# Four stacked attention layers with feed-forward and mixture-of-experts blocks

A Trainium2 kernel in raw Bass, and a series of changes to it. Each change is traced through the code, then its result is given.

The kernel runs four layers on one core from per-engine instruction lists (`A`, `V`, `G`, `P`, `SP`), each counted instruction raising its engine's semaphore and each consumer waiting on a (semaphore, value) token. `pipe` interleaves generators: each round it starts at most one and then steps every live one, and that fixes the order of each engine's list. In the last attention `build(n)` splits queries and keys into three bf16 parts, writes them to `d_pt` and stages them into one of three `sets`; `max_gen(n, h_)` computes row maxima and sends them through `d_mr` into `qs[48:51]`; `at_gen(n, h_)` does the scores, the exponential and the value product. The semaphores `s_pw`, `s_st`, `s_mw` and `s_mr` alternate by `n % 2` and are awaited at totals computed from `k_ = n // 2`. The dictionaries `setdone` and `scored` hold `P` tokens that keep restaging behind the last readers of a set and the last waiters on a semaphore.

## The inputs

The reference program's inputs, by name, type and shape:

~~~text
L0_attn_x: float32 [16, 256, 128]
L0_attn_norm_weight: float32 [128]
L0_attn_Wk: float32 [64, 128]
L0_attn_Wv: float32 [128, 128]
L0_attn_Wq: float32 [64, 128]
L0_attn_eta: float32 [64]
L0_attn_Wout: float32 [128, 128]
L0_ffn_W1: float32 [512, 128]
L0_ffn_b1: float32 [512]
L0_ffn_W2: float32 [128, 512]
L0_ffn_b2: float32 [128]
L1_attn_norm_g: float32 [128]
L1_attn_norm_b: float32 [128]
L1_attn_qw: float32 [128, 128]
L1_attn_kw: float32 [128, 128]
L1_attn_vw: float32 [128, 128]
L1_attn_ow: float32 [128, 128]
L1_attn_ob: float32 [128]
L1_attn_ffn_norm_g: float32 [128]
L1_attn_ffn_norm_b: float32 [128]
L1_attn_w1: float32 [256, 128]
L1_attn_b1: float32 [256]
L1_attn_w2: float32 [128, 256]
L1_attn_b2: float32 [128]
L1_ffn_gate_w: float32 [128, 4]
L1_ffn_gate_b: float32 [4]
L1_ffn_dp_w1: float32 [128, 64]
L1_ffn_dp_b1: float32 [64]
L1_ffn_dp_w2: float32 [64, 1]
L1_ffn_dp_b2: float32 [1]
L1_ffn_ew1: float32 [4, 128, 256]
L1_ffn_eb1: float32 [4, 256]
L1_ffn_ew2: float32 [4, 256, 128]
L1_ffn_eb2: float32 [4, 128]
L2_attn_mem_W: float32 [128, 128]
L2_attn_mem_b: float32 [128]
L2_attn_P: float32 [10, 128]
L2_attn_Wi: float32 [128, 128]
L2_attn_bi: float32 [128]
L2_attn_Wl1: float32 [128, 128]
L2_attn_bl1: float32 [128]
L2_attn_Wl2: float32 [128, 128]
L2_attn_bl2: float32 [128]
L2_attn_Wo: float32 [128, 128]
L2_attn_bo: float32 [128]
L2_attn_fgate: float32 [1]
L2_attn_lrate: float32 [1]
L2_attn_Wg: float32 [128, 256]
L2_attn_bg: float32 [128]
L2_attn_W1: float32 [512, 128]
L2_attn_b1: float32 [512]
L2_attn_W2: float32 [128, 512]
L2_attn_b2: float32 [128]
L2_attn_g1: float32 [128]
L2_attn_be1: float32 [128]
L2_attn_g2: float32 [128]
L2_attn_be2: float32 [128]
L2_attn_g3: float32 [128]
L2_attn_be3: float32 [128]
L2_ffn_gate: float32 [128, 8]
L2_ffn_W1: float32 [8, 128, 512]
L2_ffn_b1: float32 [8, 512]
L2_ffn_W2: float32 [8, 512, 128]
L2_ffn_b2: float32 [8, 128]
L2_ffn_Ws1: float32 [128, 512]
L2_ffn_bs1: float32 [512]
L2_ffn_Ws2: float32 [512, 128]
L2_ffn_bs2: float32 [128]
L3_attn_w_qkv: float32 [384, 128]
L3_attn_b_qkv: float32 [384]
L3_attn_w_out: float32 [128, 128]
L3_attn_b_out: float32 [128]
L3_ffn_w1: float32 [8, 128, 512]
L3_ffn_b1: float32 [8, 512]
L3_ffn_w2: float32 [8, 512, 128]
L3_ffn_b2: float32 [8, 128]
L3_ffn_gate_w: float32 [128, 8]
L3_ffn_gate_b: float32 [8]
~~~

## The kernel

This version passes the check below. Parts that the changes do not touch are left out, as marked.

~~~python
from contextlib import ExitStack
import numpy as np
import concourse.bass as bass
from concourse import mybir
ALU = mybir.AluOpType
ACT = mybir.ActivationFunctionType
F32 = mybir.dt.float32
I32 = mybir.dt.int32
BF16 = mybir.dt.bfloat16
AX = mybir.AxisListType.X
T = 4096
NB, S = 16, 256
TW = 512
NT = T // TW
C = 8
NC = S // C
EARLY = [
    ("wk", 128), ("wq", 128), ("wv", 128), ("wout", 128), ("f1", 512), ("f2", 512),
    ("q1", 128), ("k1", 128), ("v1", 128), ("o1", 128), ("w11", 256), ("w12", 256),
    ("gw1", 4), ("dw1", 64), ("dw2", 1),
]
WEIGHTS = [
# ... lines 23 to 26 left out
BIASES = [
# ... lines 28 to 35 left out
CONSTS = [
# ... lines 37 to 41 left out
ECONSTS = [("sel", 1024), ("dq", 256), ("dk", 256)]
def offsets(table):
    at, n = {}, 0
    for name, w in table:
        at[name] = (n, w)
        n += w
    return at, n
WAT, NW = offsets(WEIGHTS)
EAT, NE = offsets(EARLY + ECONSTS)
BAT, NBI = offsets(BIASES)
CAT, NCO = offsets(CONSTS)
def constants():
# ... lines 54 to 82 left out
    c["desc"] = np.tile(8.0 - np.arange(8), (128, 1))
    c["par"] = (p[:, None] // 64 == (p[None, :] // C) % 2)
    c["i40"] = np.tile(np.arange(40)[None, :], (128, 1))
    c["pcol"] = p[:, None]
    c["colr"] = np.tile(np.concatenate([(p // 8) % 4 == r for r in range(4)])[None, :], (128, 1))
    c["colr"] = np.tile(c["colr"], 1)
    return {n: np.asarray(a, np.float32) for n, a in c.items()}
class Eng:
    def __init__(self, sem):
        self.sem, self.n, self.items = sem, 0, []
    def __call__(self, fn, *waits):
        self.items.append((fn, flat(waits), True))
        self.n += 1
        return (self.sem, self.n)
    def chain(self, fn, *waits):
        return self(fn, (self.sem, self.n), *waits)
    def last(self):
        return (self.sem, self.n)
    def dma(self, fn, tok, *waits):
        self.items.append((lambda e: fn(e).then_inc(tok[0], 16), flat(waits), False))
    def play(self, eng):
        seen = {}
        for fn, waits, counted in self.items:
            for sem, v in waits:
                if v > seen.get(id(sem), 0):
                    eng.wait_ge(sem, v)
                    seen[id(sem)] = v
            r = fn(eng)
            if counted:
                r.then_inc(self.sem, 1)
def flat(waits):
    out = []
    for w in waits:
        if isinstance(w, list):
            out += flat(w)
        elif w is not None:
            out.append(w)
    return out
class Ring:
    def __init__(self, ids):
        self.idle = [(k, []) for k in ids]
        self.n = len(self.idle)
    def get(self):
        return self.idle.pop(0)
    def free(self, k, *toks):
        self.idle.append((k, list(toks)))
    def reset(self):
        assert len(self.idle) == self.n
        self.idle = [(k, []) for k, _ in sorted(self.idle)]
def pipe(gens, depth):
    gens = iter(gens)
    live = []
    while True:
        if len(live) < depth:
            g = next(gens, None)
            if g is not None:
                live.append(g)
        if not live:
            return
        for g in list(live):
            if next(g, 1) is not None:
                live.remove(g)
def program(nc, xT, early, wts, bia, con, m1, m2, m3, outT):
    with ExitStack() as ctx:
        def sb(name, shape, dt=F32):
            return ctx.enter_context(nc.sbuf_tensor(name, shape, dt))
        def sem(name):
            return ctx.enter_context(nc.semaphore(name))
        A, V, G, P, SP = (Eng(sem("s_" + n)) for n in ("act", "dve", "pool", "pe", "sp"))
        BIG = [sb(f"big{i}", [128, T]) for i in range(8)]
        WT = sb("wt", [128, NW])
        BI = sb("bi", [128, NBI])
        CO = sb("co", [128, NCO])
        MW = sb("mw", [128, 8192])
        TMP = sb("tmp", [128, 9, TW])
        SM = sb("sm", [128, 1100])
        PS = ctx.enter_context(nc.psum_tensor("ps", [128, 8, 512], F32))
        def W(n, a=0, b=None):
            if n in EAT:
                o, w = EAT[n]
                return MW[:, 2048 + o + a:2048 + o + (w if b is None else b)]
            o, w = WAT[n]
            return WT[:, o + a:o + (w if b is None else b)]
        def B(n, a=0, b=None):
            o, w = BAT[n]
            return BI[:, o + a:o + (w if b is None else b)]
        def K(n, a=0, b=None):
            if n in EAT:
                return W(n, a, b)
            o, w = CAT[n]
            return CO[:, o + a:o + (w if b is None else b)]
        smat = [0]
        def small(n):
            a = smat[0]
            smat[0] += n
            assert smat[0] <= 1100
            return SM[:, a:a + n]
        PB = Ring(range(8))
        TB = Ring(range(9))
        RST = small(32)
        RR = Ring(range(8))
        def mm(out, lhsT, rhs, start=True, stop=True):
            return lambda e: e.matmul(out, lhsT, rhs, start=start, stop=stop)
        def mms(*fs):
            def go(e):
                for f in fs:
                    r = f(e)
                return r
            return go
        def act(out, in_, f, scale=1.0, bias=None, **kw):
            if f == ACT.Copy:
                return lambda e: e.activation(out, in_, f, scale=scale, **kw)
            return lambda e: e.activation(out, in_, f, bias=K("zero")[0:out.shape[0], :] if bias is None else bias,
                                          scale=scale, **kw)
        def tt(out, a, b, op):
            return lambda e: e.tensor_tensor(out, a, b, op)
        def ts(out, a, s1, s2, op0, op1=None):
            if op1 is None:
                return lambda e: e.tensor_scalar(out, a, s1, None, op0)
            return lambda e: e.tensor_scalar(out, a, s1, s2, op0, op1)
        def stt(out, a, s, b, op0, op1):
            return lambda e: e.scalar_tensor_tensor(out=out, in0=a, scalar=s, in1=b, op0=op0, op1=op1)
        def ttr(out, a, b, acc):
            return lambda e: e.tensor_tensor_reduce(out, a, b, 1.0, 0.0, ALU.mult, ALU.add, acc)
        def red(out, a, op=ALU.add):
            return lambda e: e.tensor_reduce(out, a, AX, op)
        def rcp(out, a):
            return lambda e: e.reciprocal(out, a)
        def tr(out, a):
            n = a.shape[0]
            return lambda e: e.transpose(out, a, K("ident")[0:n, 0:n])
        def cp(out, a):
            return lambda e: e.tensor_copy(out, a)
        MU, AD, SU, MX, MN = ALU.mult, ALU.add, ALU.subtract, ALU.max, ALU.min
        def bar():
            toks = [e.last() for e in (A, V, G, P)]
            for e in (A, V, G, P):
                e.items.append((lambda eng: None, toks, False))
            for r in (PB, TB, RR):
                r.reset()
            return toks
        def sl(t):
            return slice(t * TW, (t + 1) * TW)
        s_x, s_w, s_c, s_m1, s_m2, s_m3 = (sem(n) for n in ("d_x", "d_w", "d_c", "d_m1", "d_m2", "d_m3"))
        X = BIG[1]
# ... lines 228 to 235 left out
        def rstd_gen(sq, k, eps, mean, res, floor=None, n=TW):
            nb = (n + 127) // 128
            m = min(n, 128)
            b, w = PB.get()
            p = P(mms(*[mm(PS[0:m, b, j:j + 1], TMP[:, k, 128 * j:128 * j + m], K("mean" if mean else "one", 0, 1))
                        for j in range(nb)]), sq, w)
            yield
            kr, w = RR.get()
            r = RST[0:m, 4 * kr:4 * kr + nb]
            a = A(act(r, PS[0:m, b, 0:nb], ACT.Sqrt, bias=None if eps is None else eps[0:m]), p, w)
            yield
            v = V(ts(r, r, floor or 0.0, None, MX), a)
# ... lines 248 to 255 left out
        def ln_gen(src, dst, t, eps=None, gb=None, rms=False, wait=()):
            s = sl(t)
            if not rms:
# ... lines 259 to 263 left out
                x = dst
            else:
                v = None
                x = src
# ... lines 268 to 271 left out
            res = []
            yield from rstd_gen(a, k, K("eps5") if eps is None else eps, True, res)
            b, p = res[0]
            if gb is None:
                v = V(tt(dst[:, s], x[:, s], PS[:, b, :], MU), p, v)
            else:
                v = V(stt(dst[:, s], x[:, s], gb[0], PS[:, b, :], MU, MU), p, v)
            PB.free(b, v)
            if gb is not None and len(gb) == 2:
                yield
                A(act(dst[:, s], dst[:, s], ACT.Identity, bias=gb[1]), v)
        def lin_gen(t, dst, w, src, f, bias=None, scale=1.0):
            b, wt = PB.get()
            p = P(mm(PS[:, b, :], w, src[:, sl(t)]), wt)
            yield
            a = A(act(dst[:, sl(t)], PS[:, b, :], f, bias=bias, scale=scale), p)
            PB.free(b, a)
# ... lines 289 to 346 left out
        RND = 12582912.0
# ... lines 348 to 354 left out
        def fin0(t):
            def f(b, p):
                V(stt(X[:, sl(t)], PS[:, b, :], B("f2b"), X[:, sl(t)], AD, AD), p)
                return V.chain(tt(X[:, sl(t)], X[:, sl(t)], XN[:, sl(t)], AD))
            return f
# ... lines 360 to 362 left out
        def cv(buf, c, r=slice(0, 128)):
            return buf[r, 128 * c:128 * c + 128]
        U = BIG[7]
        Mst = U[:, 0:1024].rearrange("p (a d) -> p a d", a=8)
        Mun = U[:, 1024:2048].rearrange("p (a d) -> p a d", a=8)
        EKBL = U[:, 2048:3072].rearrange("p (a h f) -> p a h f", a=8, h=2)
        RT = [U[:, 3072:3776].rearrange("p (j x) -> p j x", j=8), TMP[:, 0:2, :].rearrange("p a n -> p (a n)")[:, 0:704]
              .rearrange("p (j x) -> p j x", j=8)]
        EXP = TMP[:, 2:4, :].rearrange("p a n -> p (a n)")[:, 0:704].rearrange("p (j x) -> p j x", j=8)
# ... lines 372 to 377 left out
        SC = [TMP[:, 6 + i, :] for i in range(2)]
# ... lines 379 to 381 left out
        KEM = [XN[:, 256 * i:256 * i + 256].rearrange("p (k n) -> p k n", k=2) for i in range(2)]
        def sv(i):
            o = SC[i]
            return dict(ek=o[:, 0:64], kap=o[:, 64:65], eb=o[:, 65:66], vs=o[:, 66:67], c=o[:, 67:68],
                        G=o[:, 68:92], e1=o[:, 92:172], rep=o[:, 172:252], B=o[:, 252:260], F=o[:, 260:268],
                        x=o[:, 268:356], t8=o[:, 356:364], kapn=o[:, 364:365], nB=o[:, 365:373],
                        K3=o[:, 373:400], C2=o[:, 400:424], d8=o[:, 424:432], u8=o[:, 432:440])
# ... lines 389 to 412 left out
        def outer(a, n, b, m):
            return (a.rearrange("p (x y) -> p x y", y=1).broadcast_to((128, n, m)),
                    b.rearrange("p (x y) -> p x y", x=1).broadcast_to((128, n, m)))
        def prep(c):
# ... lines 417 to 430 left out
            yield
            vv = V(tt(grm.rearrange("p (k b s) -> p k b s", k=3, b=NB),
                      PS[:, 0, 0:384].rearrange("p (k b s) -> p k b s", k=3, b=NB),
                      K("hid").rearrange("p (k b s) -> p k b s", k=1, s=1).broadcast_to((128, 3, NB, C)), MU), p1)
            prep.b[0] = [vv]
            yield
            for k_, buf in ((0, KB), (1, EK)):
                G.chain(tt(KEM[i][:, k_, :], cv(buf, c), K("par"), MU), old)
            yield
            a1 = A(act(vch[i], PS[:, 1, 0:128], ACT.Copy), p2, old)
# ... lines 441 to 444 left out
            v = V(red(s["G"].rearrange("p (k s) -> p k s", k=3),
                      grm.rearrange("p (k b s) -> p k s b", k=3, b=NB)), vv, old)
            gk, gg, gv = s["G"][:, 0:8], s["G"][:, 8:16], s["G"][:, 16:24]
            g = G(tt(s["c"], s["eb"], s["vs"], MU), a2)
# ... lines 449 to 523 left out
        for c in range(NC):
            i = c % 2
            s = sv(i)
            ahead = prep(c + 1) if c + 1 < NC else iter(())
            rdy = prep.ready[c]
            crep, vrep, vvr = s["rep"][:, 0:8], s["rep"][:, 8:16], s["rep"][:, 16:80]
            K3 = s["K3"].rearrange("p (t x) -> p t x", x=3)
            C2 = s["C2"].rearrange("p (t x) -> p t x", x=3)
            ps4 = PS[:, 4, 0:256].rearrange("p (k n) -> p k n", k=2)
            msrc = Mst if c == 0 else Mun
            for half in range(2):
                p = P(mms(*[mm(ps4[:, :, 16 * a_:16 * a_ + 16], msrc[:, a_, :], KEM[i][:, :, 16 * a_:16 * a_ + 16])
# ... lines 536 to 542 left out
            v = V(tt(km, mst, s["kap"], MU), rdy, V.last())
            v = V(tt(mk.rearrange("p (b s) -> p b s", b=NB), PS[:, 6, 0:128].rearrange("p (b s) -> p b s", b=NB),
                     K("hid").rearrange("p (b s) -> p b s", s=1).broadcast_to((128, NB, C)), MU), p1)
            vk = V.chain(red(pv, mk.rearrange("p (b s) -> p s b", b=NB)))
            vg = V(ttr(mk2, PS[:, 6, 128:256], K("ident"), g0), p2)
            v = V(ts(tmp8, vrep, km, None, MU), vk)
# ... lines 549 to 585 left out
            for t in range(C):
                w_ = Wst[:, t:t + 1]
                last = t == C - 1
                m = 1 if last else 3
                vX = V(stt(Xv[:, 0:m], C2[:, t, 0:m], w_, C1v[:, 0:m], MU, AD), aw, vC)
                if not last:
# ... lines 592 to 602 left out
                vA = V(stt(Av, Yv[:, 0:1], 1e-5, qst, MU, AD), vY, vq)
                m = 1 if t + 1 == C - 1 else 3
                vC = V(ts(C1v[:, 0:m], K3[:, t + 1, 0:m], dt3[:, t + 1, 10:11], None, MU), vd, vX)
                if m == 3:
# ... lines 607 to 643 left out
        def mo_gen(b_):
# ... lines 645 to 647 left out
            p = P(mm(PS[:, b, 0:256], Mst[h, b_ // 2, :],
                     Q[h, :].rearrange("p (c b j) -> p b c j", b=NB, c=NC)[:, b_]), w)
            yield
            k, w = TB.get()
# ... lines 652 to 658 left out
            v = V(tt(BIG[0][:, c0].rearrange("p (c j) -> p c j", c=NC),
                     X[:, :].rearrange("p (c b j) -> p b c j", b=NB, c=NC)[:, b_],
                     PS[:, b, 0:256].rearrange("p (c j) -> p c j", c=NC), AD), p)
            PB.free(b, v)
        pipe((mo_gen(b_) for b_ in range(NB)), 4)
        bar()
        X = BIG[0]
        XG, XA, QF, KF, YF = BIG[2], BIG[3], BIG[4], BIG[5], BIG[6]
        XN = BIG[1]
# ... lines 668 to 674 left out
        def group_norm(src, dst, g_, b_):
            for n in range(NB):
                V.chain(lambda e, n=n: e.bn_stats(bst, src[:, n * S:(n + 1) * S]))
                V.chain(lambda e, n=n: e.bn_aggr(agg, bst))
# ... lines 679 to 690 left out
            v = V.last()
            for n in range(NB):
                c0 = slice(n * S, (n + 1) * S)
                if n % 2:
                    A(act(dst[:, c0], src[:, c0], ACT.Identity, scale=gsc[:, n:n + 1], bias=gsc[:, 16 + n:17 + n]), v)
                else:
                    V(ts(dst[:, c0], src[:, c0], gsc[:, n:n + 1], gsc[:, 16 + n:17 + n], MU, AD), v)
            bar()
# ... lines 699 to 717 left out
        AB = BIG[7]
        KM = [AB[:, 1024 * i:1024 * i + 1024].rearrange("p (r n) -> p r n", r=4) for i in range(2)]
        VM = [AB[:, 2048 + 1024 * i:3072 + 1024 * i].rearrange("p (a r n) -> p a r n", a=2, r=4) for i in range(2)]
        KT_ = [BIG[6][:, 256 * i:256 * i + 256].rearrange("p (a n) -> p a n", a=2) for i in range(2)]
        VTK = [BIG[6][:, 512 + 256 * i:768 + 256 * i].rearrange("p (a n) -> p a n", a=2) for i in range(2)]
        SBD = [BIG[6][:, 1024 + 128 * i:1152 + 128 * i] for i in range(2)]
        YT = [BIG[6][:, 1280 + 256 * i:1536 + 256 * i] for i in range(2)]
# ... lines 725 to 727 left out
        def ret_gen(n):
# ... lines 729 to 755 left out
            for g_ in range(4):
# ... lines 757 to 771 left out
                for h in range(2):
# ... lines 773 to 775 left out
                    for r in range(4):
                        fs.append(mm(o, VM[i][:, h, r, r32], S1[ks][:, h, r, :], start=(h == 0 and r == 0), stop=(r == 3)))
                py = P(mms(*fs), done, gg, vsb, wy)
                sring.free(ks, py)
# ... lines 780 to 788 left out
            setfree[i] = [v, p, py]
        pipe((ret_gen(n) for n in range(NB)), 2)
        bar()
        group_norm(XA, XG, B("fg1"), B("fb1"))
        def fin1(t):
            def f(b, p):
                v = V(stt(X[:, sl(t)], PS[:, b, :], B("b12"), X[:, sl(t)], AD, AD), p)
                return V.chain(tt(X[:, sl(t)], X[:, sl(t)], XA[:, sl(t)], AD))
            return f
# ... lines 798 to 800 left out
        R = [BIG[7][:, 256 * i:256 * i + 256] for i in range(8)]
        def r3(ap, n):
            return ap[:, 0:32 * n].rearrange("p (b e) -> p b e", e=n)
        def bc(ap, n):
            return ap.rearrange("p (b e) -> p b e", e=1).broadcast_to((128, 32, n))
        def logits(wt, n, bias, dst):
            p = P(mms(*[mm(PS[:, 0, n * k:n * k + n], XN[:, 128 * k:128 * k + 128], wt) for k in range(32)]))
            if bias is None:
                V.chain(cp(dst[:, 0:32 * n], PS[:, 0, 0:32 * n]), p)
            else:
                V.chain(tt(r3(dst, n), r3(PS[:, 0, :], n),
                           bias.rearrange("p (b e) -> p b e", b=1).broadcast_to((128, 32, n)), AD), p)
        def softmax8(lg, n, tmp):
            m, z = small(32), small(32)
            V.chain(red(m, r3(lg, n), MX))
            V.chain(tt(r3(lg, n), r3(lg, n), bc(m, n), SU))
            a = A(act(lg[:, 0:32 * n], lg[:, 0:32 * n], ACT.Exp), V.last())
            V.chain(red(z, r3(lg, n)), a)
            V.chain(rcp(z, z))
            V.chain(tt(r3(lg, n), r3(lg, n), bc(z, n), MU))
# ... lines 821 to 830 left out
                def fin(bo, p):
                    v = V(stt(TMP[:, kb, :], PS[:, bo, :], b2(e_), TMP[:, kb, :], AD, MU), p, a0)
                    v2 = V.chain(tt(X[:, sl(t)], X[:, sl(t)], TMP[:, kb, :], AD))
                    TB.free(kb, v2)
                    return v
# ... lines 836 to 894 left out
        def xt_gen(k, dst):
            b, w = PB.get()
            p = P(mms(*[tr(PS[:, b, 128 * j:128 * j + 128], XN[:, 128 * (k + j):128 * (k + j) + 128])
                        for j in range(4)]), w)
            yield
            a = A(act(dst[:, 128 * k:128 * k + 512], PS[:, b, :], ACT.Copy), p)
            PB.free(b, a)
        pipe((xt_gen(4 * k, XT) for k in range(8)), 2)
        bar()
        d_idx = nc.dram_tensor("d_idx", (4096,), mybir.dt.uint32).ap()
        d_xt = nc.dram_tensor("d_xt", (4096, 136), F32).ap()
        d_acc = nc.dram_tensor("d_acc", (4096, 128), F32).ap()
        d_xs = nc.dram_tensor("d_xs", (5120, 128), F32).ap()
        d_ys = nc.dram_tensor("d_ys", (5120, 128), F32).ap()
# ... lines 909 to 913 left out
        IX = small(32).bitcast(mybir.dt.uint32)
        def views(a, n, b, m):
            return (a[:, 0:n].rearrange("p (x y) -> p x y", y=1).broadcast_to((128, n, m)),
                    b.rearrange("p (x y) -> p x y", x=1).broadcast_to((128, n, m)))
# ... lines 918 to 923 left out
        def b32(ap):
            return ap.rearrange("p (b e) -> p b e", b=1).broadcast_to((128, 32, 8))
# ... lines 926 to 934 left out
        def prefix(m, out, tmp):
            p = P(mms(mm(PS[:, 0, 0:256], K("lt"), m), mm(PS[:, 0, 256:512], K("one"), m)), V.last())
            V.chain(cp(tmp, PS[:, 0, 256:512]), p)
            x, y = tmp, out
            for sh in (1, 2, 4, 8, 16):
                V.chain(cp(y[:, 0:8 * sh], x[:, 0:8 * sh]))
                V.chain(tt(y[:, 8 * sh:256], x[:, 8 * sh:256], x[:, 0:256 - 8 * sh], AD))
                x, y = y, x
            V.chain(tt(x, x, PS[:, 0, 256:512], SU))
            V.chain(tt(out, x, PS[:, 0, 0:256], AD))
# ... lines 945 to 961 left out
        OH = BIG[4][:, :].bitcast(BF16).rearrange("p (x n) -> p x n", n=32)
        OL = BIG[5][:, :].bitcast(BF16).rearrange("p (x v n) -> p x v n", v=2, n=16)
        V.chain(tt(OH, *views(ph, 256, K("i40", 0, 32), 32), ALU.is_equal))
        LO = BIG[6][:, 0:2048].bitcast(BF16).rearrange("p (x n) -> p x n", n=16)
# ... lines 966 to 975 left out
        IDX = BIG[6][:, 2048:2048 + 32].bitcast(mybir.dt.uint32).rearrange("p (h l) -> p h l", h=2)
# ... lines 977 to 1006 left out
        def gx(e_):
            return BIG[3][:, 544 * e_:544 * e_ + 544] if e_ < 7 else BIG[7][:, 0:544]
        def experts2():
            YO = [BIG[5][:, 512 * i:512 * i + 512] for i in range(8)]
            def gen(e_):
# ... lines 1012 to 1049 left out
                PB.free(bo, v)
                before = (s_s[e_ - 1], 64) if e_ else (s_z, 64)
                for q in range(4):
                    c = 4 * e_ + q
# ... lines 1054 to 1067 left out
        XP = DG[0:32, 0:2048].rearrange("p (b d) -> p b d", b=16)
# ... lines 1069 to 1076 left out
        SCL = 128 ** -0.5
        def win_gen(k):
            half = k % 2
            nk = 160 if half else 128
            q0 = 128 * k
            b, w = PB.get()
# ... lines 1083 to 1085 left out
            sc_ = TMP[:, kt, 0:nk]
            v = V(stt(sc_, PS[:, b, 0:nk], SCL, K("band") if half else K("band0"), MU, AD), p, w)
            PB.free(b, v)
            v = V.chain(red(wm[:, k:k + 1], sc_, MX))
# ... lines 1090 to 1118 left out
        def kn_gen(src, dst, n0, n):
            k, w = TB.get()
            a = A(act(TMP[:, k, 0:n], src[:, n0:n0 + n], ACT.Square), w)
            yield
            res = []
            yield from rstd_gen(a, k, None, False, res, 1e-12, n)
            b, p = res[0]
            v = V(tt(dst[:, n0:n0 + n], src[:, n0:n0 + n], PS[:, b, 0:n], MU), p)
            PB.free(b, v)
# ... lines 1128 to 1134 left out
        DF = DG
# ... lines 1136 to 1169 left out
        PB = Ring(range(7))
        def gr_gen(k, n, h2, df):
# ... lines 1172 to 1180 left out
            last = n != 128
            p = P(mm(PS[:, 7, 0:128], TMP[0:n, kt, 0:128], TMP[0:n, kt, 128:256], start=(k == 0 and not last), stop=last), a)
            TB.free(kt, p)
        pipe([gr_gen(k, 128, H2, DF) for k in range(32)] + [gr_gen(0, 10, ph2, pdf)], 3)
# ... lines 1185 to 1192 left out
        PB = Ring(range(8))
        TB = Ring(range(8))
        MO = KN
# ... lines 1196 to 1225 left out
        TB = Ring(range(9))
# ... lines 1227 to 1229 left out
        def fin2(t):
            def f(b, p):
                return V(stt(H1[:, sl(t)], PS[:, b, :], B("b22"), X2[:, sl(t)], AD, AD), p)
            return f
# ... lines 1234 to 1239 left out
        def fin2s(t):
            def f(b, p):
                v = V(stt(X[:, sl(t)], PS[:, b, :], B("bs2"), X[:, sl(t)], AD, AD), p)
                return V.chain(tt(X[:, sl(t)], X[:, sl(t)], H1[:, sl(t)], AD))
            return f
# ... lines 1245 to 1252 left out
        XU = BIG[5]
# ... lines 1254 to 1265 left out
        SCR = BIG[7][:, 3072:4096]
# ... lines 1267 to 1269 left out
        EXI, IXP = SCR[:, 600:640].bitcast(I32), IX
# ... lines 1271 to 1305 left out
        XSA, XSB = BIG[6], BIG[7][:, 2048:3072]
        xs3 = d_xs.rearrange("(i p) d -> p i d", p=128)
        ys3 = d_ys.rearrange("(i p) d -> p i d", p=128)
        def tile(i):
            return XSA[:, 128 * i:128 * i + 128] if i < 32 else XSB[:, 128 * (i - 32):128 * (i - 31)]
        for g_ in range(5):
            sbv = (XSA[:, 1024 * g_:1024 * g_ + 1024] if g_ < 4 else XSB).rearrange("p (i d) -> p i d", i=8)
            SP.dma(lambda e, g_=g_, sbv=sbv: e.dma_start(sbv, xs3[:, 8 * g_:8 * g_ + 8, :]), (s_lx[g_], 16), (s_sx, 512))
        QF, KF, VF, CF = BIG[2], BIG[3], BIG[4], BIG[5]
# ... lines 1315 to 1317 left out
        def v3_gen(k):
            b, w = PB.get()
            p = P(mms(*[mm(PS[:, b, 128 * j:128 * j + 128], XN[:, 128 * (k + j):128 * (k + j) + 128], W("qkv", 256, 384))
                        for j in range(4)]), w)
            yield
            v = V(tt(VF3[:, k:k + 4, :], PS[:, b, :].rearrange("p (b d) -> p b d", b=4),
                     B("bv3").rearrange("p (b d) -> p b d", b=1).broadcast_to((128, 4, 128)), AD), p)
            PB.free(b, v)
        pipe((v3_gen(4 * k) for k in range(8)), 2)
        bar()
        def e3_gen(i):
# ... lines 1329 to 1334 left out
            def first(e, k=k, b=b):
                x = e.value_load(EXI[0:1, i:i + 1], min_val=0, max_val=7)
                return e.matmul(PS[:, b, :], TMP[:, k, 0:128], MW[:, bass.ds(x * 512, 512)], start=True, stop=True)
# ... lines 1338 to 1345 left out
            for j in range(4):
                if j % 4 == 3:
                    v = V(ts(TMP[:, k, 384:512], PS[:, b, 384:512], b1t[:, i, 3:4], 0.0, AD, MX), p, a)
                else:
                    a = A(act(TMP[:, k, 128 * j:128 * j + 128], PS[:, b, 128 * j:128 * j + 128], ACT.Relu,
                              bias=b1t[:, i, j:j + 1]), p)
            PB.free(b, a, v)
            yield
            b, w = PB.get()
            def second(e, k=k, b=b):
                x = e.value_load(EXI[0:1, i:i + 1], min_val=0, max_val=7)
                e.matmul(PS[:, b, 0:128], ohT[:, i:i + 1].broadcast_to((128, 128)), W("b2r"), start=True, stop=False)
                for j in range(4):
                    r = e.matmul(PS[:, b, 0:128], TMP[:, k, 128 * j:128 * j + 128],
                                 MW[:, bass.ds(x * 512 + (4096 + 128 * j), 128)], start=False, stop=(j == 3))
                return r
            p = P(second, a, v, w)
            TB.free(k, p)
            yield
            v = V(cp(tile(i), PS[:, b, 0:128]), p)
            PB.free(b, v)
            if i % 8 == 7:
                g_ = i // 8
                sbv = (XSA[:, 1024 * g_:1024 * g_ + 1024] if g_ < 4 else XSB).rearrange("p (i d) -> p i d", i=8)
                SP.dma(lambda e: e.dma_start(ys3[:, 8 * g_:8 * g_ + 8, :], sbv), (s_wy, 16 * g_ + 16), v)
        pipe((e3_gen(i) for i in range(40)), 4)
        for e_ in (A, V, G, P):
            e_.items.append((lambda eng: None, [(s_wy, 80)], False))
        bar()
        YG = BIG[1][:, :].rearrange("p (b d) -> p b d", b=32)
        def y3_gather(k):
            G.dma(lambda e: e.indirect_dma_start(
                YG[:, k, :], None, d_ys, bass.IndirectOffsetOnAxis(ap=IXP[:, k:k + 1], axis=0)), (s_gy, 0), (s_wy, 80))
        EN = CF
        esum = small(8)
        def en_gen(t):
            k, w = TB.get()
            a = A(act(TMP[:, k, :], QF[:, sl(t)], ACT.Square), w)
            yield
            b, w = PB.get()
            p = P(mm(PS[:, b, :], K("s8"), TMP[:, k, :]), a, w)
            TB.free(k, p)
            yield
            a = A(act(EN[:, sl(t)], PS[:, b, :], ACT.Sqrt, accum_out=esum[:, t:t + 1]), p)
            PB.free(b, a)
        pipe((en_gen(t) for t in range(NT)), 3)
        bar()
        et = small(2)
        V(red(et[:, 0:1], esum))
        p = P(mm(PS[:, 0, 0:1], K("one"), et[:, 0:1]), V.last())
        V(ts(et[:, 1:2], PS[:, 0, 0:1], 0.1 / (128.0 * T), None, MU), p)
        V.chain(ts(EN[:, :], EN[:, :], et[:, 1:2], None, ALU.is_gt))
        V.chain(tt(KF[:, :], KF[:, :], EN[:, :], MU))
        bar()
        ISQ = float(np.float32(1.0) / np.sqrt(np.float32(8.0)))
        def half(buf, i):
            return buf[:, 2048 * i:2048 * i + 2048].bitcast(BF16).rearrange("p (h n) -> p h n", h=16)
        sets = [(half(MW, 0), half(MW, 1)), (half(MW, 2), half(MW, 3)), (half(BIG[5], 0), half(BIG[5], 1))]
        PTT = [BIG[6][:, 512 * i:512 * i + 512].rearrange("p (a n) -> p a n", a=2) for i in range(8)]
        AT = BIG[7]
        PQ = [[AT[:, 768 * i + 384 * j:768 * i + 384 * j + 384].bitcast(BF16).rearrange("p (a n) -> p a n", a=3)
               for j in range(2)] for i in range(2)]
        V9 = [AT[:, 1536 + 288 * i:1824 + 288 * i].rearrange("p (a h d) -> p a h d", a=2, d=9) for i in range(2)]
        RES = AT[:, 2112:2368]
        M3 = [AT[:, 2368 + 128 * i:2496 + 128 * i].bitcast(BF16) for i in range(2)]
        MXB = [AT[:, 2624 + 48 * i:2672 + 48 * i].bitcast(BF16).rearrange("p (a k h) -> p a k h", a=2, h=16)
               for i in range(2)]
        MX_ = [AT[:, 2720 + 32 * i:2752 + 32 * i].rearrange("p (a h) -> p a h", a=2) for i in range(2)]
        MXR = AT[:, 2784:2816].rearrange("p (a h) -> p a h", a=2)
        IDB = AT[:, 2816:2880].bitcast(BF16)
        ZR = [AT[:, 2880 + 32 * i:2912 + 32 * i].rearrange("p (a h) -> p a h", a=2) for i in range(2)]
        d_pt = nc.dram_tensor("d_pt", (NB, 2, 3, 128, 256), BF16).ap()
        d_mr = nc.dram_tensor("d_mr", (NB, 48, 256), BF16).ap()
        s_pw, s_st, s_mw, s_mr = ([sem(f"d_{n_}{i}") for i in range(2)] for n_ in ("pw", "st", "mw", "mr"))
        V(cp(IDB, K("ident")))
        for q_, k_ in sets:
            V(lambda e, k_=k_: e.memset(k_[32:64], 1.0))
        for i in range(2):
            V(lambda e, i=i: e.memset(V9[i], 1.0))
        bar()
        ptr = Ring(range(8))
        v9free, setdone, maxtok, scored, bld = [[], []], {}, {}, {}, {}
        QROW = (0, 0, 0, 1, 1, 2)
        KROW = (0, 1, 2, 0, 1, 0)
        def build(n):
            i, st_ = n % 2, sets[n % 3]
            c0 = n * S
            k_ = n // 2
            for j, src in ((0, QF), (1, KF)):
                x_ = src[:, c0:c0 + S]
                pq = PQ[i][j]
                G.chain(cp(pq[:, 0, :], x_), *([(s_pw[i], 32 * k_)] if k_ else []))
                G.chain(tt(RES, x_, pq[:, 0, :], SU))
                G.chain(cp(pq[:, 1, :], RES))
                G.chain(tt(RES, RES, pq[:, 1, :], SU))
                g = G.chain(cp(pq[:, 2, :], RES))
                SP.dma(lambda e, j=j, pq=pq: e.dma_start(d_pt[n, j].rearrange("a p n -> p a n"), pq), (s_pw[i], 0), g)
            for j, rows in ((0, QROW), (1, KROW)):
                for t, part in enumerate(rows):
                    SP.dma(lambda e, j=j, t=t, part=part: e.dma_start(
                        st_[j][8 * t:8 * t + 8], d_pt[n, j, part].rearrange("(h d) n -> d h n", d=8)),
                        (s_st[i], 0), (s_pw[i], 32 * k_ + 32), setdone[n - 3] if n > 2 else None,
                        scored[n - 2] if n > 1 else None)
            bld[n] = (s_st[i], 192 * k_ + 192)
        def max_gen(n, h_):
            i = n % 2
            qs, ks = sets[n % 3]
            b, w = PB.get()
            p = P(mms(*[mm(PS[:, b, 256 * a_:256 * a_ + 256], qs[0:48, h_, 128 * a_:128 * a_ + 128], ks[0:48, h_, :])
                        for a_ in range(2)]), bld[n], w)
            if h_ == 15:
                scored[n] = p
            yield
            v = V(red(MX_[i][:, :, h_], PS[:, b, :].rearrange("p (h n) -> p h n", h=2), MX), p)
            PB.free(b, v)
            if h_ < 15:
                return
            yield
            V.chain(ts(MX_[i], MX_[i], -1.0, None, MU))
            V.chain(cp(MXB[i][:, :, 0, :], MX_[i]), maxtok.get(n - 2))
            V.chain(tt(MXR, MX_[i], MXB[i][:, :, 0, :], SU))
            V.chain(cp(MXB[i][:, :, 1, :], MXR))
            V.chain(tt(MXR, MXR, MXB[i][:, :, 1, :], SU))
            v = V.chain(cp(MXB[i][:, :, 2, :], MXR))
            b, w = PB.get()
            p = P(mms(*[mm(PS[0:48, b, 128 * a_:128 * a_ + 128], MXB[i][:, a_].rearrange("p k h -> p (k h)"), IDB)
                        for a_ in range(2)]), v, w)
            yield
            k_ = n // 2
            v = V(cp(M3[i][0:48, :], PS[0:48, b, 0:256]), p, *([(s_mw[i], 16 * k_)] if k_ else []))
            PB.free(b, v)
            maxtok[n] = p
            SP.dma(lambda e: e.dma_start(d_mr[n], M3[i][0:48, :]), (s_mw[i], 0), v)
            SP.dma(lambda e: e.dma_start(qs[48:51].rearrange("p h n -> p (h n)"),
                                         d_mr[n].rearrange("(k h) n -> k (h n)", k=3)),
                   (s_mr[i], 0), (s_mw[i], 16 * k_ + 16), setdone[n - 2] if n > 1 else None)
        def at_gen(n, h_):
            i = n % 2
            c0 = n * S
            qs, ks = sets[n % 3]
            if h_ == 0:
                y3_gather(2 * n)
                y3_gather(2 * n + 1)
                g = G(cp(V9[i][:, :, :, 0:8], VF3[:, 2 * n:2 * n + 2, :].rearrange("p a (h d) -> p a h d", d=8)), v9free[i])
                con_[n] = (g,) + PB.get()
            if h_ == 3 and n + 2 < NB:
                build(n + 2)
            g, bo, wo = con_[n]
            b, w = PB.get()
            p = P(mms(*[mm(PS[:, b, 256 * jh:256 * jh + 256], ks[0:51, h_, 128 * jh:128 * jh + 128], qs[0:51, h_, :])
                        for jh in range(2)]), (s_mr[i], 16 * (n // 2) + 16), w)
            yield
            kt, wt = ptr.get()
            a = A(act(PTT[kt], PS[:, b, :].rearrange("p (a n) -> p a n", a=2), ACT.Exp, scale=ISQ), p, wt)
            PB.free(b, a)
            yield
            py = P(mms(*[mm(PS[:, bo, 144 * ih + 9 * h_:144 * ih + 9 * h_ + 9], PTT[kt][:, jh, 128 * ih:128 * ih + 128],
                            V9[i][:, jh, h_, :], start=(jh == 0), stop=(jh == 1)) for ih in range(2) for jh in range(2)]),
                   a, g, wo)
            ptr.free(kt, py)
            if h_ < 15:
                return
            v9free[i] = [py]
            setdone[n] = py
            yield
            c9 = PS[:, bo, 0:288].rearrange("p (a h d) -> p a h d", a=2, d=9)
            v = V(rcp(ZR[i], c9[:, :, :, 8]), py)
            k, w = TB.get()
            c8 = TMP[:, k, 0:256].rearrange("p (a h d) -> p a h d", a=2, d=8)
            v = V.chain(tt(c8, c9[:, :, :, 0:8],
                           ZR[i].rearrange("p a (h d) -> p a h d", d=1).broadcast_to((128, 2, 16, 8)), MU), w)
            yield
            p = P(mms(*[tr(PS[:, bo, 128 * a_:128 * a_ + 128], TMP[:, k, 128 * a_:128 * a_ + 128]) for a_ in range(2)]), v)
            yield
            a = A(act(TMP[:, k, 256:512], PS[:, bo, 0:256], ACT.Copy), p)
            yield
            p = P(mm(PS[:, bo, 0:256], W("w3o"), TMP[:, k, 256:512]), a)
            TB.free(k, p)
            yield
            v = V(stt(X[:, c0:c0 + S], PS[:, bo, 0:256], B("bo3"), X[:, c0:c0 + S], AD, AD), p)
            PB.free(bo, v)
        con_ = {}
        build(0)
        build(1)
        def order():
            for n in range(NB):
                for h_ in range(16):
                    yield at_gen(n, h_)
                    if n + 1 < NB and h_ < 8:
                        yield max_gen(n + 1, 2 * h_)
                        yield max_gen(n + 1, 2 * h_ + 1)
        pipe((max_gen(0, h_) for h_ in range(16)), 6)
        pipe(order(), 6)
        bar()
        for k in range(8):
            b, w = PB.get()
            p = P(mms(*[tr(PS[:, b, 128 * q:128 * q + 128], YG[:, 4 * k + q, :]) for q in range(4)]), w, (s_gy, 512))
            v = V(tt(X[:, 512 * k:512 * k + 512], X[:, 512 * k:512 * k + 512], PS[:, b, :], AD), p)
            PB.free(b, v)
        done = bar()
        s_o = sem("d_o")
        SP.dma(lambda e: e.dma_start(outT, X[:, :]), (s_o, 16), done)
        SP.items.append((lambda eng: None, [(s_o, 16)], False))
        block = ctx.enter_context(nc.Block())
        @block.sync
        def _(e):
            SP.play(e)
        @block.scalar
        def _(e):
            A.play(e)
        @block.vector
        def _(e):
            V.play(e)
        @block.gpsimd
        def _(e):
            G.play(e)
        @block.tensor
        def _(e):
            P.play(e)
def kernel(**inp):
    import concourse.bacc as bacc
    from concourse.bass_utils import run_bass_kernel_spmd as run
    f = {k: np.asarray(v) for k, v in inp.items()}
    def pad(a):
        out = np.zeros((128, a.shape[1]), np.float32)
        out[:a.shape[0]] = a
        return out
    def blocks(a):
        n = a.shape[0] // 128
        return a.reshape(n, 128, a.shape[1]).transpose(1, 0, 2).reshape(128, -1)
    def col(a):
        return a.reshape(-1, 128).T
    def row(a):
        return np.broadcast_to(a.reshape(1, -1), (128, a.size))
    L0, L1, L2, L3 = "L0_attn_", "L1_attn_", "L2_attn_", "L3_attn_"
    w = dict(
        wk=np.concatenate([f[L0 + "Wk"].T] * 2, 1), wq=np.concatenate([f[L0 + "Wq"].T] * 2, 1), wv=f[L0 + "Wv"].T,
        wout=f[L0 + "Wout"].T, f1=f["L0_ffn_W1"].T, f2=blocks(f["L0_ffn_W2"].T),
        q1=f[L1 + "qw"].T, k1=f[L1 + "kw"].T, v1=f[L1 + "vw"].T, o1=f[L1 + "ow"].T, w11=f[L1 + "w1"].T,
        w12=blocks(f[L1 + "w2"].T), gw1=f["L1_ffn_gate_w"], dw1=f["L1_ffn_dp_w1"], dw2=pad(f["L1_ffn_dp_w2"]),
        wi=f[L2 + "Wi"].T, wl1=f[L2 + "Wl1"].T, wl2=f[L2 + "Wl2"].T, memT=f[L2 + "mem_W"].T, wo2=f[L2 + "Wo"].T,
        wg=blocks(f[L2 + "Wg"].T), w21=f[L2 + "W1"].T, w22=blocks(f[L2 + "W2"].T), gw2=f["L2_ffn_gate"],
        ws1=f["L2_ffn_Ws1"], ws2=blocks(f["L2_ffn_Ws2"]), pT=f[L2 + "P"].T,
        qkv=f[L3 + "w_qkv"].T, w3o=f[L3 + "w_out"].T, gw3=f["L3_ffn_gate_w"],
        b2r=pad(f["L3_ffn_b2"]))
    b = dict(
        nw=col(f[L0 + "norm_weight"]), eta=np.concatenate([f[L0 + "eta"]] * 2).reshape(128, 1),
        f1b=col(f["L0_ffn_b1"]), f2b=col(f["L0_ffn_b2"]),
        g1=col(f[L1 + "norm_g"]), b1n=col(f[L1 + "norm_b"]), ob1=col(f[L1 + "ob"]), fg1=col(f[L1 + "ffn_norm_g"]),
        fb1=col(f[L1 + "ffn_norm_b"]), b11=col(f[L1 + "b1"]), b12=col(f[L1 + "b2"]),
        gb1=row(f["L1_ffn_gate_b"]), db1=pad(f["L1_ffn_dp_b1"].reshape(-1, 1)), db2=row(f["L1_ffn_dp_b2"]),
        eb1=col(f["L1_ffn_eb1"].reshape(-1)), eb2=col(f["L1_ffn_eb2"].reshape(-1)),
        memb=col(f[L2 + "mem_b"]), bi=col(f[L2 + "bi"]), bl1=col(f[L2 + "bl1"]), bl2=col(f[L2 + "bl2"]),
        bo2=col(f[L2 + "bo"]), fgate=row(f[L2 + "fgate"]), lrate=row(f[L2 + "lrate"]), bg=col(f[L2 + "bg"]),
        b21=col(f[L2 + "b1"]), b22=col(f[L2 + "b2"]), g21=col(f[L2 + "g1"]), be21=col(f[L2 + "be1"]),
        g22=col(f[L2 + "g2"]), be22=col(f[L2 + "be2"]), g23=col(f[L2 + "g3"]), be23=col(f[L2 + "be3"]),
        m2b1=col(f["L2_ffn_b1"].reshape(-1)), m2b2=col(f["L2_ffn_b2"].reshape(-1)), bs1=col(f["L2_ffn_bs1"]),
        bs2=col(f["L2_ffn_bs2"]),
        bqkv=col(f[L3 + "b_qkv"]), bo3=col(f[L3 + "b_out"]), m3b1=col(f["L3_ffn_b1"].reshape(-1)),
        gb3=row(f["L3_ffn_gate_b"]), bv3=row(f[L3 + "b_qkv"][256:384]))
    def moe(w1, w2):
        e = w1.shape[0]
        return np.concatenate([w1.transpose(1, 0, 2).reshape(128, -1),
                               w2.reshape(e, -1, 128, 128).transpose(2, 0, 1, 3).reshape(128, -1)], 1)
    c = constants()
    arrays = {
        "xT": f["L0_attn_x"].reshape(NB, NC, C, 128).transpose(3, 1, 0, 2).reshape(128, T),
        "early": np.concatenate([w[n] for n, _ in EARLY] + [c[n] for n, _ in ECONSTS], 1),
        "wts": np.concatenate([w[n] for n, _ in WEIGHTS], 1),
# ... lines 1615 to 1622 left out
    args = [nc.dram_tensor(k, v.shape, F32, kind="ExternalInput").ap() for k, v in arrays.items()]
    args.append(nc.dram_tensor("outT", (128, T), F32, kind="ExternalOutput").ap())
    program(nc, *args)
    r = run(nc, [arrays], core_ids=[0])
    return np.ascontiguousarray(r.results[0]["outT"].T).reshape(NB, S, 128)
~~~

## The check

Each version is built for the chip and then run in the instruction-level simulator with its race detector on. The run must end, and the outputs must be finite and agree with the reference within bounds. A version can fail by a data race (a PSUM bank conflict among them), a semaphore race, a deadlock, NaN or inf, wrong values, a read of memory that it has not written, or a refusal by the build. The simulator fills memory that was never written with NaN and refuses most reads of bytes that still belong to an earlier tile.

## Change 1, to the kernel above

~~~diff
--- before.py
+++ after.py
@@ -1444,8 +1444,7 @@
                 for t, part in enumerate(rows):
                     SP.dma(lambda e, j=j, t=t, part=part: e.dma_start(
                         st_[j][8 * t:8 * t + 8], d_pt[n, j, part].rearrange("(h d) n -> d h n", d=8)),
-                        (s_st[i], 0), (s_pw[i], 32 * k_ + 32), setdone[n - 3] if n > 2 else None,
-                        scored[n - 2] if n > 1 else None)
+                        (s_st[i], 0), (s_pw[i], 32 * k_ + 32), setdone.get(n - 3), scored.get(n - 2))
             bld[n] = (s_st[i], 192 * k_ + 192)
         def max_gen(n, h_):
             i = n % 2
@@ -1478,12 +1477,14 @@
             SP.dma(lambda e: e.dma_start(d_mr[n], M3[i][0:48, :]), (s_mw[i], 0), v)
             SP.dma(lambda e: e.dma_start(qs[48:51].rearrange("p h n -> p (h n)"),
                                          d_mr[n].rearrange("(k h) n -> k (h n)", k=3)),
-                   (s_mr[i], 0), (s_mw[i], 16 * k_ + 16), setdone[n - 2] if n > 1 else None)
+                   (s_mr[i], 0), (s_mw[i], 16 * k_ + 16), setdone.get(n - 2))
         def at_gen(n, h_):
             i = n % 2
             c0 = n * S
             qs, ks = sets[n % 3]
             if h_ == 0:
+                if n + 2 < NB:
+                    build(n + 2)
                 y3_gather(2 * n)
                 y3_gather(2 * n + 1)
                 g = G(cp(V9[i][:, :, :, 0:8], VF3[:, 2 * n:2 * n + 2, :].rearrange("p a (h d) -> p a h d", d=8)), v9free[i])
@@ -1528,13 +1529,14 @@
         build(0)
         build(1)
         def order():
+            for h_ in range(16):
+                yield max_gen(0, h_)
             for n in range(NB):
                 for h_ in range(16):
                     yield at_gen(n, h_)
                     if n + 1 < NB and h_ < 8:
                         yield max_gen(n + 1, 2 * h_)
                         yield max_gen(n + 1, 2 * h_ + 1)
-        pipe((max_gen(0, h_) for h_ in range(16)), 6)
         pipe(order(), 6)
         bar()
         for k in range(8):
~~~

The change adds a `build(n + 2)` call at head 0 of `at_gen` beside the one at head 3, uses `.get` lookups, and moves the `max_gen(0, h_)` generators into `order()`. Two things are to be checked: whether the increments of `s_pw` and `s_st` match the counts `build` computes, and whether `P` issues the work that feeds `s_mr[0]` before `at_gen(0, 0)` waits on it.

`build(0)` issues two DMAs on `s_pw[0]`, 32 in all, and twelve on `s_st[0]`, 192. With `k_ = 1`, `build(2)` counts on 64 and 384. It now runs in `at_gen(0, 0)` and again in `at_gen(0, 3)`, so the totals become 96 and 576. The second call's `cp(pq[:, 0, :], x_)` on `G` overwrites `PQ[0][0]` in `BIG[7]` behind `(s_pw[i], 32 * k_)`, a 32 that `build(0)` alone reached. The first call's DMA out of `PQ[0][0]` waits for its own `g`, and nothing makes `G` wait for it to finish reading before that overwrite.

On `P`, `at_gen(0, 0)` starts one round after `max_gen(0, 15)` and waits for `s_mr[0]` at 16. The matmuls over `MXB` that lead to `s_mr[0]` come on the third step of `max_gen(0, 15)`, a round later, behind that wait. This would be a deadlock.

A deadlock needs every queue idle, though. From the first `build(2)` up to the second, `G` waits for nothing from `P`, so the race on `BIG[7]` is met first.

Verdict: it fails with a data race.

Result: the version failed with a data race.

~~~text
RaceCondition: Single-core race (core 0)
READ(big7) without proper synchronization with prior op WRITE(big7) which is Pool instruction #1510, but this READ is only synchronized with Pool instructions through #1501. The current op is SDMA packets on HWDGE queue of SP (qSPDynamicHW) engines 0,1,2,3,4,5,6,7,8,9,10,11,12,13,14,15 (#60 on engine 0).
Prior Instruction I-20207 :  PL TensorCopy wait:S[s_pool]>=1406 out=[dt.bfloat16@big7_set:[[8192, 128], [1, 256]]] in=[dt.float32@big2_set+512:[[4096, 128], [1, 256]]]  update:S[s_pool]++1
[cut]
~~~

## Change 2, to the kernel above

~~~diff
--- before.py
+++ after.py
@@ -1424,7 +1424,7 @@
             V(lambda e, i=i: e.memset(V9[i], 1.0))
         bar()
         ptr = Ring(range(8))
-        v9free, setdone, maxtok, scored, bld = [[], []], {}, {}, {}, {}
+        v9free, setdone, maxtok, bld = [[], []], {}, {}, {}
         QROW = (0, 0, 0, 1, 1, 2)
         KROW = (0, 1, 2, 0, 1, 0)
         def build(n):
@@ -1444,8 +1444,7 @@
                 for t, part in enumerate(rows):
                     SP.dma(lambda e, j=j, t=t, part=part: e.dma_start(
                         st_[j][8 * t:8 * t + 8], d_pt[n, j, part].rearrange("(h d) n -> d h n", d=8)),
-                        (s_st[i], 0), (s_pw[i], 32 * k_ + 32), setdone[n - 3] if n > 2 else None,
-                        scored[n - 2] if n > 1 else None)
+                        (s_st[i], 0), (s_pw[i], 32 * k_ + 32), setdone.get(n - 3))
             bld[n] = (s_st[i], 192 * k_ + 192)
         def max_gen(n, h_):
             i = n % 2
@@ -1453,8 +1452,6 @@
             b, w = PB.get()
             p = P(mms(*[mm(PS[:, b, 256 * a_:256 * a_ + 256], qs[0:48, h_, 128 * a_:128 * a_ + 128], ks[0:48, h_, :])
                         for a_ in range(2)]), bld[n], w)
-            if h_ == 15:
-                scored[n] = p
             yield
             v = V(red(MX_[i][:, :, h_], PS[:, b, :].rearrange("p (h n) -> p h n", h=2), MX), p)
             PB.free(b, v)
@@ -1478,18 +1475,18 @@
             SP.dma(lambda e: e.dma_start(d_mr[n], M3[i][0:48, :]), (s_mw[i], 0), v)
             SP.dma(lambda e: e.dma_start(qs[48:51].rearrange("p h n -> p (h n)"),
                                          d_mr[n].rearrange("(k h) n -> k (h n)", k=3)),
-                   (s_mr[i], 0), (s_mw[i], 16 * k_ + 16), setdone[n - 2] if n > 1 else None)
+                   (s_mr[i], 0), (s_mw[i], 16 * k_ + 16))
         def at_gen(n, h_):
             i = n % 2
             c0 = n * S
             qs, ks = sets[n % 3]
             if h_ == 0:
+                if n + 2 < NB:
+                    build(n + 2)
                 y3_gather(2 * n)
                 y3_gather(2 * n + 1)
                 g = G(cp(V9[i][:, :, :, 0:8], VF3[:, 2 * n:2 * n + 2, :].rearrange("p a (h d) -> p a h d", d=8)), v9free[i])
                 con_[n] = (g,) + PB.get()
-            if h_ == 3 and n + 2 < NB:
-                build(n + 2)
             g, bo, wo = con_[n]
             b, w = PB.get()
             p = P(mms(*[mm(PS[:, b, 256 * jh:256 * jh + 256], ks[0:51, h_, 128 * jh:128 * jh + 128], qs[0:51, h_, :])
@@ -1528,13 +1525,14 @@
         build(0)
         build(1)
         def order():
+            for h_ in range(16):
+                yield max_gen(0, h_)
             for n in range(NB):
                 for h_ in range(16):
                     yield at_gen(n, h_)
                     if n + 1 < NB and h_ < 8:
                         yield max_gen(n + 1, 2 * h_)
                         yield max_gen(n + 1, 2 * h_ + 1)
-        pipe((max_gen(0, h_) for h_ in range(16)), 6)
         pipe(order(), 6)
         bar()
         for k in range(8):
~~~

The change removes `scored` and the `setdone` wait on the `s_mr` DMA, moves `build(n + 2)` to head 0 with a `.get` lookup, and moves `max_gen(0, h_)` into `order()`. Two things are to be checked: whether `build(n)` finds `setdone[n - 3]` recorded before overwriting its set, and whether `P` issues what `s_mr[0]` depends on before `at_gen(0, 0)` waits for it.

`at_gen(0, 15)` records `setdone[0]` on its third step. `at_gen(1, 0)` starts one round after it and runs `build(3)` at once, a round before that record, so `sets[0]` would be restaged with no wait for its readers.

`at_gen(0, 0)` starts one round after `max_gen(0, 15)`. Its wait for `s_mr[0]` at 16 stands on `P` ahead of the matmuls over `MXB`, which `max_gen(0, 15)` issues on its third step and which `s_mr[0]` needs. `P` would stop for good.

The break comes earlier, in the `build(2)` that `at_gen(0, 0)` queues. Its staging raises `s_st[0]` past 192, the total of `build(0)`, which `max_gen(0, 0)` awaits. With `scored` gone and `setdone.get(-1)` giving `None`, it waits for `s_pw[0]` at 64 and never for `P`. Its increments can stand in for missing ones of `build(0)`, the hazard the Trainium skill ("DMA: Bandwidth & Descriptors") gives for DMAs sharing a semaphore. `SP` issues it without `P`, before all queues can go idle: a semaphore race on `s_st[0]`.

Verdict: it fails with a semaphore race.

Result: the version failed with a semaphore race.

~~~text
SemaphoreRace: SP (I-144) increments semaphore 143:d_st0 from 192 to 208 and is not ordered after PE (I-28795)'s wait for it >= 192, which can be met by SP (I-110) (incremented it to 16), SP (I-111) (incremented it to 32), SP (I-112) (incremented it to 48), SP (I-113) (incremented it to 64), SP (I-114) (incremented it to 80), SP (I-115) (incremented it to 96), SP (I-116) (incremented it to 112), SP (I-117) (incremented it to 128), SP (I-118) (incremented it to 144), SP (I-119) (incremented it to 160), SP (I-120) (incremented it to 176), SP (I-121) (incremented it to 192) and also by SP (I-111) (incremented it to 32), SP (I-112) (incremented it to 48), SP (I-113) (incremented it to 64), SP (I-114) (incremented it to 80), SP (I-115) (incremented it to 96), SP (I-116) (incremented it to 112), SP (I-117) (incremented it to 128), SP (I-118) (incremented it to 144), SP (I-119) (incremented it to 160), SP (I-120) (incremented it to 176), SP (I-121) (incremented it to 192) and this update: on hardware the wait may pass after either.
~~~

## Change 3, to the kernel above

~~~diff
--- before.py
+++ after.py
@@ -1444,8 +1444,7 @@
                 for t, part in enumerate(rows):
                     SP.dma(lambda e, j=j, t=t, part=part: e.dma_start(
                         st_[j][8 * t:8 * t + 8], d_pt[n, j, part].rearrange("(h d) n -> d h n", d=8)),
-                        (s_st[i], 0), (s_pw[i], 32 * k_ + 32), setdone[n - 3] if n > 2 else None,
-                        scored[n - 2] if n > 1 else None)
+                        (s_st[i], 0), (s_pw[i], 32 * k_ + 32), setdone.get(n - 3), scored.get(n - 2))
             bld[n] = (s_st[i], 192 * k_ + 192)
         def max_gen(n, h_):
             i = n % 2
@@ -1478,12 +1477,14 @@
             SP.dma(lambda e: e.dma_start(d_mr[n], M3[i][0:48, :]), (s_mw[i], 0), v)
             SP.dma(lambda e: e.dma_start(qs[48:51].rearrange("p h n -> p (h n)"),
                                          d_mr[n].rearrange("(k h) n -> k (h n)", k=3)),
-                   (s_mr[i], 0), (s_mw[i], 16 * k_ + 16), setdone[n - 2] if n > 1 else None)
+                   (s_mr[i], 0), (s_mw[i], 16 * k_ + 16), setdone.get(n - 2))
         def at_gen(n, h_):
             i = n % 2
             c0 = n * S
             qs, ks = sets[n % 3]
             if h_ == 0:
+                if n + 2 < NB:
+                    build(n + 2)
                 y3_gather(2 * n)
                 y3_gather(2 * n + 1)
                 g = G(cp(V9[i][:, :, :, 0:8], VF3[:, 2 * n:2 * n + 2, :].rearrange("p a (h d) -> p a h d", d=8)), v9free[i])
~~~

The change adds a call of `build(n + 2)` at head 0 of `at_gen`, keeps the call at head 3, and turns the `setdone` and `scored` lookups into `.get`. Two things are to be checked: whether `setdone[n - 3]` exists at each call of `build(n)`, and whether the total increments of `s_pw[i]` and `s_st[i]` agree with the values computed from `k_`.

For `n < 3` the key `n - 3` is never stored, and no earlier `n` has staged the set. `at_gen(0, 15)` stores `setdone[0]` on its third step, one round after `at_gen(1, 0)` has started. The call of `build(3)` at head 0 therefore gets `None`; the call at head 3, nine rounds after head 0, finds the token. The first staging of each reused set goes unguarded.

`build(0)` takes `s_pw[0]` to 32 and `s_st[0]` to 192. `build(2)`, with `k_ = 1`, counts on 64 and 384, but its two calls take them to 96 and 576. In the second call `G` overwrites `PQ[0][0]` in `BIG[7]` behind `(s_pw[i], 32 * k_)`, which is 32 and already seen. The first call's DMA from `PQ[0][0]` to `d_pt[2, 0]` waits for its own `g` only, so nothing orders the overwrite after that read.

Those bytes are rewritten unchanged, but 96 is also what the staging of `build(4)` awaits before its own writes. The race on `BIG[7]` belongs to `build(2)`, ahead of `build(3)` on `SP`, so it is met first.

Verdict: it fails with a data race.

Result: the version failed with a data race.

~~~text
RaceCondition: Single-core race (core 0)
READ(big7) without proper synchronization with prior op WRITE(big7) which is Pool instruction #1510, but this READ is only synchronized with Pool instructions through #1501. The current op is SDMA packets on HWDGE queue of SP (qSPDynamicHW) engines 0,1,2,3,4,5,6,7,8,9,10,11,12,13,14,15 (#62 on engine 0).
Prior Instruction I-20207 :  PL TensorCopy wait:S[s_pool]>=1406 out=[dt.bfloat16@big7_set:[[8192, 128], [1, 256]]] in=[dt.float32@big2_set+512:[[4096, 128], [1, 256]]]  update:S[s_pool]++1
[cut]
~~~

## Change 4, to the kernel above

~~~diff
--- before.py
+++ after.py
@@ -1444,8 +1444,7 @@
                 for t, part in enumerate(rows):
                     SP.dma(lambda e, j=j, t=t, part=part: e.dma_start(
                         st_[j][8 * t:8 * t + 8], d_pt[n, j, part].rearrange("(h d) n -> d h n", d=8)),
-                        (s_st[i], 0), (s_pw[i], 32 * k_ + 32), setdone[n - 3] if n > 2 else None,
-                        scored[n - 2] if n > 1 else None)
+                        (s_st[i], 0), (s_pw[i], 32 * k_ + 32), setdone.get(n - 3), scored.get(n - 2))
             bld[n] = (s_st[i], 192 * k_ + 192)
         def max_gen(n, h_):
             i = n % 2
@@ -1478,18 +1477,18 @@
             SP.dma(lambda e: e.dma_start(d_mr[n], M3[i][0:48, :]), (s_mw[i], 0), v)
             SP.dma(lambda e: e.dma_start(qs[48:51].rearrange("p h n -> p (h n)"),
                                          d_mr[n].rearrange("(k h) n -> k (h n)", k=3)),
-                   (s_mr[i], 0), (s_mw[i], 16 * k_ + 16), setdone[n - 2] if n > 1 else None)
+                   (s_mr[i], 0), (s_mw[i], 16 * k_ + 16), setdone.get(n - 2))
         def at_gen(n, h_):
             i = n % 2
             c0 = n * S
             qs, ks = sets[n % 3]
             if h_ == 0:
+                if n + 2 < NB:
+                    build(n + 2)
                 y3_gather(2 * n)
                 y3_gather(2 * n + 1)
                 g = G(cp(V9[i][:, :, :, 0:8], VF3[:, 2 * n:2 * n + 2, :].rearrange("p a (h d) -> p a h d", d=8)), v9free[i])
                 con_[n] = (g,) + PB.get()
-            if h_ == 3 and n + 2 < NB:
-                build(n + 2)
             g, bo, wo = con_[n]
             b, w = PB.get()
             p = P(mms(*[mm(PS[:, b, 256 * jh:256 * jh + 256], ks[0:51, h_, 128 * jh:128 * jh + 128], qs[0:51, h_, :])
@@ -1528,13 +1527,14 @@
         build(0)
         build(1)
         def order():
+            for h_ in range(16):
+                yield max_gen(0, h_)
             for n in range(NB):
                 for h_ in range(16):
                     yield at_gen(n, h_)
                     if n + 1 < NB and h_ < 8:
                         yield max_gen(n + 1, 2 * h_)
                         yield max_gen(n + 1, 2 * h_ + 1)
-        pipe((max_gen(0, h_) for h_ in range(16)), 6)
         pipe(order(), 6)
         bar()
         for k in range(8):
~~~

The change moves `build(n + 2)` from head 3 to head 0 of `at_gen`, uses `.get` for `setdone` and `scored`, and yields `max_gen(0, h_)` from `order()` in place of its own pipe. Two things are to be checked: whether `setdone[n - 3]` is recorded when `build(n)` reads it, and whether every `P` instruction that `s_mr[0]` depends on precedes the wait in `at_gen(0, 0)`.

`at_gen(0, 15)` stores `setdone[0]` on its third step. `at_gen(1, 0)` starts one round after it and runs `build(3)` on its first step, a round before the store, so `setdone.get(0)` is `None` and the wait on the readers of `sets[0]` is missing.

`max_gen(0, 15)` and `at_gen(0, 0)` now start in neighbouring rounds of one `pipe`. In the second of these rounds `max_gen(0, 15)` issues only its `red`, while `at_gen(0, 0)` puts matmuls on `P` that wait for `s_mr[0]` at 16. The matmuls over `MXB` follow a round later, behind that wait.

The circle closes so. `P` stands at `s_mr[0]`, which is 0. `V` stands at `cp(M3[i][0:48, :], ...)`, waiting for the matmuls over `MXB`. `SP` stands at the write of `d_mr[0]`, waiting for that copy. The DMA that adds 16 to `s_mr[0]` is next on `SP`, behind that write and its `s_mw[0]` at 16. The staging of `build(3)` is further back on `SP` and never issues, so the deadlock is what is met.

Verdict: it deadlocks.

Result: the version deadlocked.

~~~text
DeadlockException: Deadlock detected!
simulate(): machine quiescent with 30 timeline(s) still parked — deadlock:
  core 0 I-15778: parked on SemWait { wait: SyncWait { sync_type: semaphore, id: 103, ant_name: Some("s_pe"), wait_mode: sem_ge_imm, wait_value: Some(2043), wait_reg: None }, receive_overhead_ns: 7 }
  core 0 I-15780: parked on DeviceAcquire { device: Engine { engine: DVE, component: WAIT_STAGE }, role: OTHER, parts: DeviceParts { mask: 65535, mode: 0 } }
  core 0 I-15782: parked on DeviceAcquire { device: Engine { engine: DVE, component: WAIT_STAGE }, role: OTHER, parts: DeviceParts { mask: 65535, mode: 0 } }
  core 0 I-15784: parked on DeviceAcquire { device: Engine { engine: DVE, component: WAIT_STAGE }, role: OTHER, parts: DeviceParts { mask: 65535, mode: 0 } }
[cut]
~~~
